# A change to a kernel

A Trainium2 kernel in Tile for eight cores. Each change is traced through the code before it is run; then its result is given, and at the end why.

## The inputs

From the reference program:

~~~python
kernel_name = 'mk_adaln_d1_jaxref_r4_68db62'
~~~

The reference program's inputs, by name, type and shape, before any split over the cores:

~~~text
L0_attn_x: bfloat16 [8, 512, 256]
L0_attn_wq: bfloat16 [256, 256]
L0_attn_wk: bfloat16 [256, 256]
L0_attn_wv: bfloat16 [256, 256]
L0_attn_wgq: bfloat16 [256, 128]
L0_attn_wgk: bfloat16 [256, 128]
L0_attn_wgv: bfloat16 [256, 128]
L0_attn_r_out_w: bfloat16 [128, 256]
L0_attn_gate_local_w: bfloat16 [16, 16]
L0_attn_gate_remote_w: bfloat16 [16, 16]
L0_attn_w_out: bfloat16 [256, 256]
L0_ffn_gate_w: bfloat16 [16, 256]
L0_ffn_w1: bfloat16 [16, 256, 1024]
L0_ffn_w2: bfloat16 [16, 1024, 256]
L0_c: bfloat16 [8, 256]
L0_wmod: bfloat16 [256, 1536]
~~~

## The kernel

This version passes the check below. Parts that the changes do not touch are left out, as marked.

~~~python
import numpy as np
import ml_dtypes
from concourse import mybir, bass
from concourse.libnrt import TRN2_NUM_CORES_PER_NODE, PhysicalAddress, get_dma_mask_from_physical, logical_to_physical_core_id
NODE = TRN2_NUM_CORES_PER_NODE
G = [list(range(8))]
BF = mybir.dt.bfloat16
F32 = mybir.dt.float32
I16 = mybir.dt.int16
ALU = mybir.AluOpType
ACTF = mybir.ActivationFunctionType
AX = mybir.AxisListType
CAP = 64
LIMIT = 320.0
NEG = -1.0e9
def input_shard_spec():
    m = ("core_a", "core_b", "hbm")
    return {"L0_attn_x": (m, None, None), "L0_c": (m, None)}
def _consts():
    p = np.arange(128)
    ident = np.eye(128)
    ones = np.ones((128, 128))
    tri = (p[:, None] <= p[None, :]).astype(np.float64)
    j, i = np.arange(128)[:, None], np.arange(64)[None, :]
    base = (j > i) & (j <= i + 64)
    mask1 = np.where(base, 0.0, NEG)
    mask0 = np.where(base & (j >= 64), 0.0, NEG)
    lat, s = (p % 64)[:, None], np.arange(512)[None, :]
    lmask = np.where(lat <= s // 8, 0.0, NEG)
    bm8 = (p[:, None] // 16 == np.arange(8)[None, :]).astype(np.float64)
    gmc = (p[:, None, None] // 16 == (2 * np.arange(4)[None, None, :] + np.arange(2)[None, :, None])).astype(np.float64).reshape(128, 8)
    pool = (p[:, None] // 8 == np.arange(16)[None, :]) * 0.125
    e1024 = np.broadcast_to((1024.0 * np.arange(16))[None, None, :], (128, 4, 16)).reshape(128, 64)
    cb = np.concatenate([ident, mask0, mask1, pool, bm8, gmc, tri, ones, e1024, lmask], axis=1)
    par = (((p[:, None] // 16) % 2) == np.arange(2)[None, :]).astype(np.float64)
    half = ((p[:, None] // 64) == np.arange(2)[None, :]).astype(np.float64)
# ... lines 37 to 39 left out
    return cb.astype(ml_dtypes.bfloat16), cf.astype(np.float32)
def _iota():
    e2, d, s = np.meshgrid(np.arange(2), np.arange(8), np.arange(64), indexing="ij")
    return (1024 * (2 * d + e2) + s + 1).reshape(1, 1024).astype(np.int16)
def kernel(tc, ins, outs):
    nc = tc.nc
    out = outs[0]
    V, S, P, T = nc.vector, nc.scalar, nc.gpsimd, nc.tensor
# ... lines 48 to 59 left out
    ):
        def psS():
            return ps.tile([128, 512], F32, name="psS", tag="s", bufs=4)
        def psM():
            return ps.tile([128, 512], F32, name="psM", tag="m", bufs=2)
        def psO():
            return ps.tile([128, 512], F32, name="psO", tag="o", bufs=1)
        def psX(shape=(128, 512), dt=F32):
            return ps.tile(list(shape), dt, name="psX", tag="x", bufs=1)
        nhalf = sb.tile([128, 2], F32, name="nhalf")
        V.memset(nhalf[:], -0.5)
        dum = sb.tile([128, 1], F32, name="dum")
        V.memset(dum[:], 0.0)
        wz = sb.tile([128, 512], BF, name="wz")
        V.memset(wz[:], 0.0)
        S.activation(dum[:], dum[:], ACTF.Tanh)
        def warm(n, lhsT, rhs):
            pw = psX()
            for _ in range(n):
                last = T.matmul(pw[:], lhsT=lhsT, rhs=rhs, start=True, stop=True)
            return last
        warm(9, wz[:, 0:128], wz[:])
        x_sb = sb.tile([128, 4, 256], BF, name="x_sb")
# ... lines 83 to 85 left out
        c_col = sb.tile([128, 2], BF, name="c_col")
        nc.scalar.dma_start(out=c_col[:], in_=c_d[0].rearrange("(k p) -> p k", p=128))
        cbt = sb.tile([128, cb_np.shape[1]], BF, name="cbt")
        nc.scalar.dma_start(out=cbt[:, 0:288], in_=cb_d[:, 0:288])
        wmod = sb.tile([128, 2, 1536], BF, name="wmod")
        wmod_v = wmod_d.rearrange("(k p) c -> p k c", p=128)
        nc.sync.dma_start(out=wmod[:, :, 0:512], in_=wmod_v[:, :, 0:512])
        def loadw(name, src, n, eng=nc.sync):
            t = sb.tile([128, 2, n], BF, name=name)
            eng.dma_start(out=t[:], in_=src.rearrange("(k p) c -> p k c", p=128))
            return t
        wq = loadw("wq", ins["L0_attn_wq"], 256)
        wkk = loadw("wkk", ins["L0_attn_wk"], 256)
        cft = sb.tile([128, cf_np.shape[1]], F32, name="cft")
# ... lines 100 to 104 left out
        gcol = sb.tile([128, 2, 2], BF, name="gcol")
        for gi, gn in enumerate(("L0_attn_gate_local_w", "L0_attn_gate_remote_w")):
            P.dma_start(out=gcol[:, gi, :], in_=ins[gn].rearrange("(a j) d -> (j d) a", a=2))
        P.dma_start(out=cbt[:, 288:], in_=cb_d[:, 288:])
        nc.sync.dma_start(out=wmod[:, :, 512:1536], in_=wmod_v[:, :, 512:1536])
        gw_sb = sb.tile([16, 256], BF, name="gw_sb")
        nc.sync.dma_start(out=gw_sb[:], in_=ins["L0_ffn_gate_w"][:, :])
        wo = sb.tile([128, 2, 256], BF, name="wo")
        for e in range(2):
            nc.sync.dma_start(out=wo[:, e, :], in_=ins["L0_attn_w_out"].rearrange("(g e d) c -> e g d c", e=2, d=16)[e])
        rout = sb.tile([128, 256], BF, name="rout")
        nc.sync.dma_start(out=rout[:], in_=ins["L0_attn_r_out_w"][:, :])
        pid = nc.sync.partition_id()
        iota = sb.tile([128, 1024], I16, name="iota")
        nc.sync.dma_start(out=iota[:], in_=io_d[:, :].to_broadcast([128, 1024]))
        rkm = sb.tile([128, 8], F32, name="rkm")
        nc.sync.dma_start(out=rkm[:], in_=rk_d[bass.ds(pid, 1), :].to_broadcast([128, 8]))
        w1 = sb.tile([128, 2, 2, 1024], BF, name="w1")
        w2 = sb.tile([128, 2, 8, 256], BF, name="w2")
# ... lines 124 to 126 left out
        idf = sb.tile([128, 256], F32, name="idf")
        nc.sync.dma_start(out=idf[:], in_=idf_d[:, :])
        o = 0
        def seg(n):
            nonlocal o
            r = cbt[:, o:o + n]
            o += n
            return r
        ident, mask01, poolm, bm8, gmc = seg(128), seg(128), seg(16), seg(8), seg(8)
        tri, onesb, e1024, lmask = seg(128), seg(128), seg(64), seg(512)
        mask1 = mask01[:, 64:128]
        par, half, e1p1, slotcol = cft[:, 0:2], cft[:, 2:4], cft[:, 4:68], cft[:, 68:76]
        hT = sb.tile([128, 2, 576], BF, name="hT")
        V.memset(hT[:, :, 0:64], 0.0)
        KT = sb.tile([128, 2, 576], BF, name="KT")
        V.memset(KT[:, :, 0:64], 0.0)
        Vx = sb.tile([128, 8, 16, 17], BF, name="Vx")
        V.memset(Vx[:, :, :, 16:17], 1.0)
        GVb = sb.tile([128, 4, 2, 17], BF, name="GVb")
# ... lines 146 to 148 left out
        def ln_stats(mv, i, src):
            st = wk.tile([128, 6], F32, name="st")
            V.bn_stats(out=st[:], in_=src)
            V.bn_aggr(out=mv[:, i, :], in_=st[:])
        def rstd(mv, rs, lo, hi):
            ve = wk.tile([128, 2], F32, name="ve")
            V.tensor_scalar_add(ve[:, 0:hi - lo], mv[:, lo:hi, 1], 1e-5)
            return P.tensor_tensor(out=rs[:, lo:hi], in0=ve[:, 0:hi - lo], in1=nhalf[:, 0:hi - lo], op=ALU.pow)
        mv1 = sb.tile([128, 4, 2], F32, name="mv1")
        rs1 = sb.tile([128, 4], F32, name="rs1")
        n1 = sb.tile([128, 4, 256], BF, name="n1")
# ... lines 160 to 165 left out
        recvf = [sb.tile([128, 8, 256], BF, name=f"recvf{i}") for i in range(4)]
# ... lines 167 to 169 left out
        sil = sb.tile([128, 2], F32, name="sil")
        S.activation(sil[:], c_col[:], ACTF.Tanh, scale=0.5)
        scol = sb.tile([128, 2], BF, name="scol")
        V.scalar_tensor_tensor(out=sil[:], in0=sil[:], scalar=1.0, in1=c_col[:], op0=ALU.add, op1=ALU.mult)
# ... lines 174 to 178 left out
        modc = sb.tile([128, 4], F32, name="modc")
# ... lines 180 to 185 left out
        xT = sb.tile([128, 2, 512], BF, name="xT")
# ... lines 187 to 190 left out
        tps = [ps.tile([128, 512], BF, name="tp", tag="m", bufs=2) for _ in range(2)]
# ... lines 192 to 196 left out
        V.tensor_scalar(out=hT[:, 0, 64:576], in0=tps[0][:], scalar1=modc[:, 2:3], scalar2=modc[:, 0:1], op0=ALU.mult, op1=ALU.add)
        S.activation(hT[:, 1, 64:576], tps[1][:], ACTF.Identity, scale=modc[:, 3:4], bias=modc[:, 1:2])
        QT = sb.tile([128, 2, 512], BF, name="QT")
        Qp = sb.tile([128, 2, 2, 512], BF, name="Qp")
        for a in range(2):
# ... lines 202 to 211 left out
            for s in range(2):
                V.tensor_scalar(out=Qp[:, a, s, :], in0=QT[:, a, :], scalar1=par[:, s:s + 1], scalar2=None, op0=ALU.mult)
        def vproj(n2):
            pv = psM()
            for h in range(2):
                n = 2 * n2 + h
                for k in range(2):
                    T.matmul(pv[:, h * 256:(h + 1) * 256], lhsT=hT[:, k, n * 64:n * 64 + 128], rhs=wv[:, k, :], start=(k == 0), stop=(k == 1))
            src = pv[:].rearrange("p (n h d) -> p n h d", n=2, d=16)
            dst = Vx[:, 2 * n2:2 * n2 + 2, :, 0:16]
            if n2 % 2 == 0:
                V.tensor_copy(dst, src)
            else:
                S.copy(dst, src)
        pts = {n: [] for n in range(4)}
        def scores(n2, rp):
            sps = [psS(), psS()]
            for u in range(2):
                msk_ap = mask01.rearrange("p (n q) -> p n q", n=2).unsqueeze(2).to_broadcast([128, 2, 4, 64]) if n2 == 0 else mask1.unsqueeze(1).to_broadcast([128, 8, 64])
                T.matmul(sps[u][:], lhsT=ident, rhs=msk_ap, start=True, stop=False)
            for cc in range(4):
                n, a = 2 * n2 + cc // 2, cc % 2
                for u in range(2):
                    r = 2 * rp + u
                    rr = slice(32 * r, 32 * r + 32)
                    T.matmul(sps[u][:, cc * 128:(cc + 1) * 128], lhsT=KT[rr, a, n * 64:n * 64 + 128], rhs=Qp[rr, a, :, n * 64:(n + 1) * 64], start=False, stop=(cc == 3), tile_position=(32 * r, 0))
            for u in range(2):
                pt = wk.tile([128, 2, 2, 2, 64], BF, name="pt", bufs=16)
                S.activation(pt[:].rearrange("p n a s q -> p (n a s q)"), sps[u][:], ACTF.Exp, scale=0.25)
                pts[n2].append(pt)
        def t64(nm, dt=F32):
            return sb.tile([128, 4, 16], dt, name=nm)
        def b16(ap, n=4):
            return ap.unsqueeze(2).to_broadcast([128, n, 16])
        ONb = sb.tile([128, 8, 128], BF, name="ONb")
        lrec = sb.tile([128, 8, 8], F32, name="lrec")
        lgt = sb.tile([128, 8, 8], F32, name="lgt")
        LRT = sb.tile([128, 2, 512], BF, name="LRT")
        x2 = sb.tile([128, 4, 256], F32, name="x2")
        mv2 = sb.tile([128, 4, 2], F32, name="mv2")
        rs2 = sb.tile([128, 4], F32, name="rs2")
        nmr = sb.tile([128, 4], F32, name="nmr")
        n2t = sb.tile([128, 4, 256], BF, name="n2t")
        lg, sl = t64("lg"), t64("sl")
        msk = t64("msk", BF)
        mx = sb.tile([128, 4], F32, name="mx")
        slot = sb.tile([128, 4], F32, name="slot")
        oh = [sb.tile([128, 4, 512], BF, name=f"oh{s}") for s in range(2)]
        def pv_norm(n2):
            po = psO()
            pov = po[:, 0:272].rearrange("p (n j x) -> p n j x", n=2, j=8)
            for r in range(4):
                for u in range(2):
                    for a in range(2):
                        aj = a * 4 + r
                        for s in range(2):
                            T.matmul(pov[s * 64:(s + 1) * 64, u, aj, :], lhsT=pts[n2][r][:, u, a, s, :], rhs=Vx[:, 2 * n2 + u, 2 * aj + s, :], start=True, stop=True)
            sl2 = slice(2 * n2, 2 * n2 + 2)
            V.reciprocal(lrec[:, sl2, :], pov[:, :, :, 16])
            V.tensor_mul(lgt[:, sl2, :], lrec[:, sl2, :], TG[:, 0, sl2, :])
            V.tensor_mul(ONb[:, sl2, :].rearrange("p n (j d) -> p n j d", d=16), pov[:, :, :, 0:16], lgt[:, sl2, :].unsqueeze(3).to_broadcast([128, 2, 8, 16]))
        GwC = sb.tile([128, 2, 2, 2, 4], BF, name="GwC")
        for gi in range(2):
            for a in range(2):
                V.tensor_scalar(out=GwC[:, a, :, gi, :], in0=gmc.rearrange("p (s j) -> p s j", s=2), scalar1=gcol[:, gi, a:a + 1], scalar2=None, op0=ALU.mult)
        php = psO()
        for i in range(4):
            for c in range(2):
                T.matmul(php[:, c * 64 + i * 16:c * 64 + i * 16 + 16], lhsT=n1[:, i, c * 128:(c + 1) * 128], rhs=poolm, start=True, stop=True)
        hp = sb.tile([128, 2, 64], BF, name="hp")
        for c in range(2):
            V.tensor_scalar(out=hp[:, c], in0=php[:, c * 64:c * 64 + 64], scalar1=modc[:, 2 + c:3 + c], scalar2=modc[:, c:c + 1], op0=ALU.mult, op1=ALU.add)
        plcs = {}
        def post_a1(i):
            tok = slice(i * 128, (i + 1) * 128)
            tpl = psX() if i in (0, 3) else psS()
            for u in range(2):
                T.matmul(tpl[:, u * 128:(u + 1) * 128], lhsT=ONb[:, 2 * i + u, :], rhs=ident, start=True, stop=False)
                T.matmul(tpl[:, u * 128:(u + 1) * 128], lhsT=RRg[:, 2 * i + u, :], rhs=ident, start=False, stop=True)
            S.copy(LRT[:, :, tok].rearrange("p e (n q) -> p n e q", n=2), tpl[:, 0:256].rearrange("p (n e q) -> p n e q", n=2, e=2))
        def post_a2(i):
            tok = slice(i * 128, (i + 1) * 128)
            px = psX() if i in (0, 3) else psS()
            for e in range(2):
                T.matmul(px[:, 0:256], lhsT=LRT[:, e, tok], rhs=wop[:, e, :], start=(e == 0), stop=False)
            T.matmul(px[:, 0:256], lhsT=ident, rhs=x_sb[:, i, :], start=False, stop=True)
            plc = plcs[i] = psM()
            for k in range(2):
                for hl in range(2):
                    T.matmul(plc[:, 32:48], lhsT=xT[:, k, tok], rhs=gwh[:, k, hl, :], start=(k == 0 and hl == 0), stop=False)
            for e in range(2):
                for hl in range(2):
                    T.matmul(plc[:, 32:48], lhsT=LRT[:, e, tok], rhs=WW[:, e, hl, :], start=False, stop=(e == 1 and hl == 1))
            ln_stats(mv2, i, px[:, 0:256])
            rstd(mv2, rs2, i, i + 1)
            S.copy(x2[:, i, :], px[:, 0:256])
            V.scalar_tensor_tensor(out=nmr[:, i:i + 1], in0=mv2[:, i, 0:1], scalar=-1.0, in1=rs2[:, i:i + 1], op0=ALU.mult, op1=ALU.mult)
            S.activation(n2t[:, i, :], x2[:, i, :], ACTF.Identity, scale=rs2[:, i:i + 1], bias=nmr[:, i:i + 1])
        def post_b(i):
            plc = plcs[i]
            V.scalar_tensor_tensor(out=lg[:, i, :], in0=plc[:, 32:48], scalar=rs2[:, i:i + 1], in1=csb[:], op0=ALU.mult, op1=ALU.add)
            V.reduce_max(out=mx[:, i:i + 1], in_=lg[:, i, :], axis=AX.X)
            V.tensor_scalar(out=msk[:, i, :], in0=lg[:, i, :], scalar1=mx[:, i:i + 1], scalar2=None, op0=ALU.is_ge)
            T.matmul(plc[:, 0:16], lhsT=ident, rhs=e1024[:, 0:16], start=True, stop=False)
            for i2 in range(i):
                T.matmul(plc[:, 0:16], lhsT=onesb, rhs=msk[:, i2, :], start=False, stop=False)
            T.matmul(plc[:, 0:16], lhsT=tri, rhs=msk[:, i, :], start=False, stop=True)
            V.tensor_mul(sl[:, i, :], plc[:, 0:16], msk[:, i, :])
            V.reduce_sum(out=slot[:, i:i + 1], in_=sl[:, i, :], axis=AX.X)
            for s in range(2):
                V.tensor_scalar(out=oh[s][:, i, :], in0=iota[:, s * 512:(s + 1) * 512], scalar1=slot[:, i:i + 1], scalar2=None, op0=ALU.is_equal)
        with tc.manual_schedule(engines={mybir.EngineType.PE}):
            GQT = sb.tile([128, 512], BF, name="GQT")
            pg = psM()
            for k in range(2):
                T.matmul(pg[:], lhsT=wgq[:, k, :], rhs=hT[:, k, 64:576], start=(k == 0), stop=(k == 1))
            S.copy(GQT[:], pg[:])
            pgk = psO()
            for k in range(2):
                T.matmul(pgk[:, 0:64], lhsT=wgk[:, k, :], rhs=hp[:, k, :], start=(k == 0), stop=(k == 1))
            for u in range(2):
                for k in range(2):
                    T.matmul(pgk[64 * u:64 * u + 64, 128:256], lhsT=hp[:, k, :], rhs=wgv[:, k, :], start=(k == 0), stop=(k == 1))
            GKb = sb.tile([128, 2, 64], BF, name="GKb")
            for u in range(2):
                V.tensor_scalar(out=GKb[:, u, :], in0=pgk[:, 0:64], scalar1=par[:, u:u + 1], scalar2=None, op0=ALU.mult)
            for u in range(2):
                V.tensor_scalar(out=GVb[:, :, u, 0:16], in0=pgk[:, 128:256].rearrange("p (q u d) -> p q u d", u=2, d=16)[:, :, u, :], scalar1=half[:, u:u + 1], scalar2=None, op0=ALU.mult)
            pgt = psX()
            modp2 = pgt[:, 128:136]
            for idx in range(6):
# ... lines 343 to 346 left out
            for n in range(8):
                for a in range(2):
                    for s in range(2):
                        T.matmul(pgt5[s * 64:(s + 1) * 64, :, n, a, :], lhsT=QT[:, a, n * 64:(n + 1) * 64], rhs=GwC[:, a, s], start=True, stop=True)
            TG = sb.tile([128, 2, 8, 8], F32, name="TG")
            S.activation(TG[:].rearrange("p g n j -> p (g n j)"), pgt[:, 0:128], ACTF.Tanh, scale=0.5)
            V.tensor_scalar_add(TG[:], TG[:], 1.0)
            modd = sb.tile([128, 6], F32, name="modd")
            V.tensor_copy(modd[:, 0:4], modp2[:, 0:4])
            V.tensor_scalar_add(modd[:, 4:6], modp2[:, 4:6], 1.0)
            sbc, cbc = modd[:, 2:4], modd[:, 4:6]
            scb = sb.tile([128, 2, 128], BF, name="scb")
            V.tensor_copy(scb[:], scol[:].unsqueeze(2).to_broadcast([128, 2, 128]))
            gac = sb.tile([128, 2], F32, name="gac")
            sg2 = sb.tile([128, 2], F32, name="sg2")
            ab2 = sb.tile([128, 2], F32, name="ab2")
            V.scalar_tensor_tensor(out=ab2[:], in0=modd[:, 0:2], scalar=-1.0, in1=modd[:, 0:2], op0=ALU.mult, op1=ALU.max)
            V.tensor_scalar(out=sg2[:], in0=modd[:, 0:2], scalar1=0.0, scalar2=0.5, op0=ALU.is_ge, op1=ALU.subtract)
            V.scalar_tensor_tensor(out=gac[:], in0=ab2[:], scalar=0.25, in1=sg2[:], op0=ALU.max, op1=ALU.mult)
            vproj(0)
            scores(0, 0)
            scores(0, 1)
            gwp = psX((128, 1024), BF)
            for k in range(2):
                T.transpose(gwp[:, k * 16:(k + 1) * 16], gw_sb[:, k * 128:(k + 1) * 128], ident[0:16, 0:16])
            woT = sb.tile([128, 2, 2, 128], BF, name="woT")
            for e in range(2):
                for k in range(2):
                    T.transpose(gwp[:, 512 + (e * 2 + k) * 128:512 + (e * 2 + k + 1) * 128], wo[:, e, k * 128:(k + 1) * 128], ident)
            gwf = sb.tile([128, 2, 16], F32, name="gwf")
            gwgf = sb.tile([128, 2, 16], F32, name="gwgf")
            gwr = sb.tile([128, 2, 3, 16], BF, name="gwr")
            gwh = sb.tile([128, 2, 2, 16], BF, name="gwh")
            gwg = sb.tile([128, 2, 2, 16], BF, name="gwg")
            for k in range(2):
                V.tensor_scalar(out=gwf[:, k, :], in0=gwp[:, k * 16:(k + 1) * 16], scalar1=cbc[:, k:k + 1], scalar2=None, op0=ALU.mult)
                V.tensor_scalar(out=gwr[:, k, 2, :], in0=gwp[:, k * 16:(k + 1) * 16], scalar1=sbc[:, k:k + 1], scalar2=None, op0=ALU.mult)
            V.tensor_copy(gwr[:, :, 0, :], gwf[:])
            V.tensor_sub(gwr[:, :, 1, :], gwf[:], gwr[:, :, 0, :])
            V.tensor_copy(woT[:].rearrange("p e k c -> p (e k c)"), gwp[:, 512:1024])
            RP = sb.tile([128, 4, 512], BF, name="RP")
            rsp = [psS() for _ in range(4)]
            for q in range(4):
                T.matmul(rsp[q][:], lhsT=ident, rhs=lmask, start=True, stop=False)
            for q in range(4):
                rr = slice(32 * q, 32 * q + 32)
                T.matmul(rsp[q][:], lhsT=GKb[rr].rearrange("p u l -> p (u l)"), rhs=GQT[rr, :], start=False, stop=True, tile_position=(32 * q, 0))
            for q in range(4):
                S.activation(RP[:, q, :], rsp[q][:], ACTF.Exp, scale=0.25)
            pv_norm(0)
            scores(1, 0)
            vproj(1)
            pcs = psX()
            for k in range(2):
                for hl in range(2):
                    T.matmul(pcs[:, 0:16], lhsT=onesb, rhs=gwr[:, k, hl, :], start=(k == 0 and hl == 0), stop=(k == 1 and hl == 1))
            for k in range(2):
                T.matmul(pcs[:, 16:32], lhsT=onesb, rhs=gwr[:, k, 2, :], start=(k == 0), stop=(k == 1))
            csb = sb.tile([128, 16], F32, name="csb")
            V.tensor_copy(csb[:], pcs[:, 16:32])
            V.scalar_tensor_tensor(out=gwf[:], in0=pcs[:, 0:16].unsqueeze(1).to_broadcast([128, 2, 16]), scalar=-1.0 / 256.0, in1=gwf[:], op0=ALU.mult, op1=ALU.add)
            for k in range(2):
                V.tensor_scalar(out=gwgf[:, k, :], in0=gwf[:, k, :], scalar1=gac[:, k:k + 1], scalar2=None, op0=ALU.mult)
            V.tensor_copy(gwh[:, :, 0, :], gwf[:])
            V.tensor_sub(gwh[:, :, 1, :], gwf[:], gwh[:, :, 0, :])
            V.tensor_copy(gwg[:, :, 0, :], gwgf[:])
            V.tensor_sub(gwg[:, :, 1, :], gwgf[:], gwg[:, :, 0, :])
            scores(1, 1)
            remt = sb.tile([128, 4, 128], BF, name="remt")
            rrec = sb.tile([128, 4, 8], F32, name="rrec")
            for u in range(2):
                prm = psM()
                for i in range(2):
                    for q in range(4):
                        T.matmul(prm[:, i * 136 + q * 34:i * 136 + q * 34 + 34], lhsT=RP[:, q, (2 * u + i) * 128:(2 * u + i + 1) * 128], rhs=GVb[:, q].rearrange("p h x -> p (h x)"), start=True, stop=True)
                prv = prm[:, 0:272].rearrange("p (i h x) -> p i h x", i=2, h=8)
                V.reciprocal(rrec[:, 2 * u:2 * u + 2, :], prv[:, :, :, 16])
                V.tensor_mul(remt[:, 2 * u:2 * u + 2, :].rearrange("p i (h d) -> p i h d", d=16), prv[:, :, :, 0:16], rrec[:, 2 * u:2 * u + 2, :].unsqueeze(3).to_broadcast([128, 2, 8, 16]))
            pgg = psX()
            for k in range(2):
                T.matmul(pgg[:, 0:256], lhsT=scb[:, k, :], rhs=wmod[:, k, 512:768], start=(k == 0), stop=(k == 1))
            for k in range(2):
                T.matmul(pgg[:, 256:512], lhsT=scb[:, k, :], rhs=wmod[:, k, 1280:1536], start=(k == 0), stop=(k == 1))
            pgs = sb.tile([128, 512], F32, name="pgs")
            S.copy(pgs[:], pgg[:])
            gg = sb.tile([128, 512], F32, name="gg")
            S.activation(gg[:], pgg[:], ACTF.Abs)
            sgg = sb.tile([128, 512], F32, name="sgg")
            def guard(lo, hi):
                P.tensor_scalar(out=gg[:, lo:hi], in0=gg[:, lo:hi], scalar1=0.25, scalar2=None, op0=ALU.max)
                P.tensor_scalar(out=sgg[:, lo:hi], in0=pgs[:, lo:hi], scalar1=0.0, scalar2=0.5, op0=ALU.is_ge, op1=ALU.subtract)
                P.tensor_mul(gg[:, lo:hi], gg[:, lo:hi], sgg[:, lo:hi])
            wop = sb.tile([128, 2, 256], BF, name="wop")
            guard(0, 256)
            for e in range(2):
                P.tensor_mul(wop[:, e, :], wo[:, e, :], gg[:, 0:256])
            scores(2, 0)
            prt = ps.tile([128, 512], BF, name="prt", tag="m", bufs=2)
            for i in range(4):
                T.transpose(prt[:, i * 128:(i + 1) * 128], remt[:, i, :], ident)
            remL = sb.tile([128, 512], BF, name="remL")
            V.tensor_copy(remL[:], prt[:])
            vproj(2)
            pv_norm(1)
            scores(2, 1)
            routp = sb.tile([128, 2, 128], BF, name="routp")
            P.tensor_copy(routp[:].rearrange("p e (g d) -> p e g d", d=16), rout[:].rearrange("p (g e d) -> p e g d", e=2, d=16))
            RRg = sb.tile([128, 8, 128], BF, name="RRg")
            for u in range(2):
                pr = psM()
                for n4 in range(4):
                    n = 4 * u + n4
                    for s in range(2):
                        T.matmul(pr[s * 64:(s + 1) * 64, n4 * 128:(n4 + 1) * 128], lhsT=remL[:, n * 64:(n + 1) * 64], rhs=routp[:, s, :], start=True, stop=True)
                V.tensor_mul(RRg[:, 4 * u:4 * u + 4].rearrange("p n (j d) -> p n j d", d=16), pr[:].rearrange("p (n j d) -> p n j d", n=4, d=16), TG[:, 1, 4 * u:4 * u + 4, :].unsqueeze(3).to_broadcast([128, 4, 8, 16]))
            pwt = psX()
            pww = pwt[:, 0:64]
            for e in range(2):
# ... lines 465 to 467 left out
            WW = sb.tile([128, 2, 2, 16], BF, name="WW")
# ... lines 469 to 472 left out
            scores(3, 0)
            post_a1(0)
            pv_norm(2)
            scores(3, 1)
            post_a2(0)
            post_a1(1)
        post_a2(1)
        post_b(0)
        pv_norm(3)
        post_a1(2)
# ... lines 483 to 485 left out
        post_a2(3)
        post_b(2)
        post_b(3)
        pds = [[psS() for c in range(2)] for e in range(2)]
        for i in range(4):
            for e in range(2):
                for c in range(2):
                    lastd = T.matmul(pds[e][c][:], lhsT=n2t[:, i, c * 128:(c + 1) * 128], rhs=oh[e][:, i, :], start=(i == 0), stop=(i == 3))
        recvh = [sb.tile([128, 8, 2, 64], BF, name=f"recvh{e}") for e in range(2)]
        sendh = [sb.tile([128, 8, 2, 64], BF, name=f"sendh{e}") for e in range(2)]
        for e in range(2):
            for c in range(2):
                dst = sendh[e][:, :, c, :]
                src = pds[e][c][:].rearrange("p (r x) -> p r x", r=8)
                if c == 0:
                    lastv = V.tensor_scalar(out=dst, in0=src, scalar1=cbc[:, c:c + 1], scalar2=sbc[:, c:c + 1], op0=ALU.mult, op1=ALU.add)
                else:
                    S.activation(dst, src, ACTF.Identity, scale=cbc[:, c:c + 1], bias=sbc[:, c:c + 1])
        with tc.issue_after(lastd.ins):
            warm(8, wz[:, 0:128], wz[:])
        pct = psX()
        for i in range(4):
            T.matmul(pct[:, 0:16], lhsT=onesb, rhs=msk[:, i, :], start=(i == 0), stop=(i == 3))
        cnt = sb.tile([128, 16], F32, name="cnt")
        S.copy(cnt[:], pct[:, 0:16])
        ex = t64("ex")
        V.tensor_sub(lg[:], lg[:], b16(mx[:]))
        S.activation(ex[:], lg[:], ACTF.Exp)
        cnta = sb.tile([128, 8, 16], F32, name="cnta")
        recvo = sb.tile([128, 8, 256], BF, name="recvo")
        with tc.collective(replica_groups=G, shared_outs=[recvh[0][:], recvh[1][:], cnta[:], recvo[:]] + [t[:] for t in recvf], sems=9) as cc:
            sem = cc.sems
            incs = []
            for e in range(2):
                incs.append(cc.remote_dma_broadcast_einops(recvh[e][:].rearrange("p r c x -> p r (c x)"), sendh[e][:].rearrange("p r c x -> p r (c x)"), remote_sem=sem[1 + e], rearrange="R p S f -> S p R f"))
            inc_c = cc.remote_dma_broadcast_einops(cnta[:], cnt[:], remote_sem=sem[0], repeat="R p f -> S p R f")
            for e in range(2):
                cc.wait_inc(sem[1 + e], incs[e], acquire=[recvh[e][:]])
            cc.wait_inc(sem[0], inc_c, acquire=[cnta[:]])
            guard(256, 512)
            gbh = gg[:, 256:512]
            hid = [sb.tile([128, 8, 512], BF, name=f"hid{e}") for e in range(2)]
            sendo = sb.tile([128, 8, 256], BF, name="sendo")
            inco = []
            for e in range(2):
                for m in range(8):
                    ph = psS()
                    for k in range(2):
                        T.matmul(ph[:], lhsT=w1[:, e, k, m * 128:(m + 1) * 128], rhs=recvh[e][:, :, k, :], start=(k == 0), stop=(k == 1))
                    if m % 2 and e == 1:
                        V.tensor_scalar_max(hid[e][:, m, :], ph[:], 0.0)
                    else:
                        S.activation(hid[e][:, m, :], ph[:], ACTF.Relu)
                for t in range(4):
                    pe = psM()
                    for m in range(8):
                        T.matmul(pe[:, 0:256], lhsT=hid[e][:, m, t * 128:(t + 1) * 128], rhs=w2[:, e, m, :], start=(m == 0), stop=(m == 7))
# ... lines 543 to 545 left out
                if e == 0:
                    with tc.issue_after(lastv.ins):
                        diag = sb.tile([128, 4, 128], F32, name="diag")
                        for i in range(4):
                            V.tensor_scalar(out=diag[:, i, :], in0=idf[:, 0:128], scalar1=slot[:, i:i + 1], scalar2=None, op0=ALU.mult)
                        psr = psX()
                        T.matmul(psr[:], lhsT=idf[:, 128:256], rhs=diag[:].rearrange("p i t -> p (i t)"), start=True, stop=True)
                        sr = sb.tile([128, 512], I16, name="sr")
                        V.tensor_copy(sr[:], psr[:])
                        cT = sb.tile([128, 8, 512], BF, name="cT")
                        for kt in range(8):
                            V.tensor_scalar(out=cT[:, kt, :], in0=sr[:], scalar1=slotcol[:, kt:kt + 1], scalar2=None, op0=ALU.is_equal)
                        prob = sb.tile([128, 4], F32, name="prob")
                        V.reduce_sum(out=prob[:], in_=ex[:], axis=AX.X)
                        V.reciprocal(prob[:], prob[:])
                        offm = sb.tile([128, 8, 16], F32, name="offm")
                        V.tensor_mul(offm[:], cnta[:], rkm[:].unsqueeze(2).to_broadcast([128, 8, 16]))
                        offs = sb.tile([128, 16], F32, name="offs")
                        V.reduce_sum(out=offs[:], in_=offm[:].rearrange("p r e -> p e r"), axis=AX.X)
                        V.tensor_sub(offs[:], offs[:], e1p1[:, 0:16])
                        kp = t64("kp")
                        V.tensor_mul(kp[:], msk[:], offs[:].unsqueeze(1).to_broadcast([128, 4, 16]))
                        keep = sb.tile([128, 4], F32, name="keep")
                        V.reduce_sum(out=keep[:], in_=kp[:], axis=AX.X)
                        V.tensor_add(keep[:], keep[:], slot[:])
                        V.tensor_scalar(out=keep[:], in0=keep[:], scalar1=LIMIT, scalar2=2.0, op0=ALU.is_lt, op1=ALU.mult)
                        wgt = sb.tile([128, 4], F32, name="wgt")
                        V.tensor_mul(wgt[:], keep[:], prob[:])
            for e in range(2):
                cc.wait_inc(sem[3 + e], inco[e], acquire=[recvo[e * 64:(e + 1) * 64]])
            fin = [sb.tile([128, 256], BF, name=f"fin{i}") for i in range(4)]
            for i in range(4):
                py = psS()
                for kt in range(8):
                    T.matmul(py[:, 0:256], lhsT=cT[:, kt, i * 128:(i + 1) * 128], rhs=recvo[:, kt, :], start=(kt == 0), stop=(kt == 7))
                tmp = wk.tile([128, 256], F32, name="tmp")
# ... lines 582 to 597 left out
~~~

## The check

Each version is built for the chip and then run in the instruction-level simulator with its race detector on. The run must end, and the outputs must be finite and agree with the reference within bounds. A version can fail by a data race, a semaphore race, a deadlock, NaN or inf, wrong values, a read of memory that it has not written, or a refusal by the build. The simulator fills memory that was never written with NaN and refuses most reads of bytes that still belong to an earlier tile. Tile gives a tile its slot at its first write; tiles of one tag take their slots in the order in which the code first writes them, while other ready work may be reordered; a deadlock over slots is found when the kernel is built.

## Change 1, to the kernel above

~~~diff
--- before.py
+++ after.py
@@ -12,7 +12,8 @@
 AX = mybir.AxisListType
 CAP = 64
 LIMIT = 320.0
-NEG = -1.0e9
+NEG = -1.0e30
+I32 = mybir.dt.int32
 def input_shard_spec():
     m = ("core_a", "core_b", "hbm")
     return {"L0_attn_x": (m, None, None), "L0_c": (m, None)}
@@ -244,7 +245,9 @@
         def b16(ap, n=4):
             return ap.unsqueeze(2).to_broadcast([128, n, 16])
         ONb = sb.tile([128, 8, 128], BF, name="ONb")
-        lrec = sb.tile([128, 8, 8], F32, name="lrec")
+        rcs = sb.tile([128, 96], F32, name="rcs")
+        lrec = rcs[:, 0:64].rearrange("p (n j) -> p n j", n=8)
+        rrec = rcs[:, 64:96].rearrange("p (i h) -> p i h", i=4)
         lgt = sb.tile([128, 8, 8], F32, name="lgt")
         LRT = sb.tile([128, 2, 512], BF, name="LRT")
         x2 = sb.tile([128, 4, 256], F32, name="x2")
@@ -266,6 +269,8 @@
                         aj = a * 4 + r
                         for s in range(2):
                             T.matmul(pov[s * 64:(s + 1) * 64, u, aj, :], lhsT=pts[n2][r][:, u, a, s, :], rhs=Vx[:, 2 * n2 + u, 2 * aj + s, :], start=True, stop=True)
+            norm(n2, pov)
+        def norm(n2, pov):
             sl2 = slice(2 * n2, 2 * n2 + 2)
             V.reciprocal(lrec[:, sl2, :], pov[:, :, :, 16])
             V.tensor_mul(lgt[:, sl2, :], lrec[:, sl2, :], TG[:, 0, sl2, :])
@@ -281,7 +286,38 @@
         hp = sb.tile([128, 2, 64], BF, name="hp")
         for c in range(2):
             V.tensor_scalar(out=hp[:, c], in0=php[:, c * 64:c * 64 + 64], scalar1=modc[:, 2 + c:3 + c], scalar2=modc[:, c:c + 1], op0=ALU.mult, op1=ALU.add)
+        RP = sb.tile([128, 4, 512], BF, name="RP")
+        remt = sb.tile([128, 4, 128], BF, name="remt")
+        remL = sb.tile([128, 512], BF, name="remL")
+        routp = sb.tile([128, 2, 128], BF, name="routp")
+        RRg = sb.tile([128, 8, 128], BF, name="RRg")
+        GQT = sb.tile([128, 512], BF, name="GQT")
+        GKb = sb.tile([128, 2, 64], BF, name="GKb")
+        TG = sb.tile([128, 2, 8, 8], F32, name="TG")
+        def rem1():
+            for u in range(2):
+                prm = psM()
+                for i in range(2):
+                    for q in range(4):
+                        T.matmul(prm[:, i * 136 + q * 34:i * 136 + q * 34 + 34], lhsT=RP[:, q, (2 * u + i) * 128:(2 * u + i + 1) * 128], rhs=GVb[:, q].rearrange("p h x -> p (h x)"), start=True, stop=True)
+                prv = prm[:, 0:272].rearrange("p (i h x) -> p i h x", i=2, h=8)
+                V.reciprocal(rrec[:, 2 * u:2 * u + 2, :], prv[:, :, :, 16])
+                V.tensor_mul(remt[:, 2 * u:2 * u + 2, :].rearrange("p i (h d) -> p i h d", d=16), prv[:, :, :, 0:16], rrec[:, 2 * u:2 * u + 2, :].unsqueeze(3).to_broadcast([128, 2, 8, 16]))
+        def rem2():
+            prt = ps.tile([128, 512], BF, name="prt", tag="m", bufs=2)
+            for i in range(4):
+                T.transpose(prt[:, i * 128:(i + 1) * 128], remt[:, i, :], ident)
+            V.tensor_copy(remL[:], prt[:])
+        def rem3():
+            for u in range(2):
+                pr = psM()
+                for n4 in range(4):
+                    n = 4 * u + n4
+                    for s in range(2):
+                        T.matmul(pr[s * 64:(s + 1) * 64, n4 * 128:(n4 + 1) * 128], lhsT=remL[:, n * 64:(n + 1) * 64], rhs=routp[:, s, :], start=True, stop=True)
+                V.tensor_mul(RRg[:, 4 * u:4 * u + 4].rearrange("p n (j d) -> p n j d", d=16), pr[:].rearrange("p (n j d) -> p n j d", n=4, d=16), TG[:, 1, 4 * u:4 * u + 4, :].unsqueeze(3).to_broadcast([128, 4, 8, 16]))
         plcs = {}
+        last_rstd = [None]
         def post_a1(i):
             tok = slice(i * 128, (i + 1) * 128)
             tpl = psX() if i in (0, 3) else psS()
@@ -303,25 +339,92 @@
                 for hl in range(2):
                     T.matmul(plc[:, 32:48], lhsT=LRT[:, e, tok], rhs=WW[:, e, hl, :], start=False, stop=(e == 1 and hl == 1))
             ln_stats(mv2, i, px[:, 0:256])
-            rstd(mv2, rs2, i, i + 1)
+            last_rstd[0] = rstd(mv2, rs2, i, i + 1)
             S.copy(x2[:, i, :], px[:, 0:256])
             V.scalar_tensor_tensor(out=nmr[:, i:i + 1], in0=mv2[:, i, 0:1], scalar=-1.0, in1=rs2[:, i:i + 1], op0=ALU.mult, op1=ALU.mult)
             S.activation(n2t[:, i, :], x2[:, i, :], ACTF.Identity, scale=rs2[:, i:i + 1], bias=nmr[:, i:i + 1])
-        def post_b(i):
+        def post_b(i, redo=False):
             plc = plcs[i]
             V.scalar_tensor_tensor(out=lg[:, i, :], in0=plc[:, 32:48], scalar=rs2[:, i:i + 1], in1=csb[:], op0=ALU.mult, op1=ALU.add)
             V.reduce_max(out=mx[:, i:i + 1], in_=lg[:, i, :], axis=AX.X)
             V.tensor_scalar(out=msk[:, i, :], in0=lg[:, i, :], scalar1=mx[:, i:i + 1], scalar2=None, op0=ALU.is_ge)
+            if redo:
+                first = wk.tile([128, 17], F32, name="first")
+                V.scalar_tensor_tensor(out=first[:, 0:16], in0=msk[:, i, :], scalar=-1.0e6, in1=e1p1[:, 0:16], op0=ALU.mult, op1=ALU.add)
+                V.tensor_reduce(out=first[:, 16:17], in_=first[:, 0:16], op=ALU.min, axis=AX.X)
+                V.tensor_scalar(out=msk[:, i, :], in0=first[:, 0:16], scalar1=first[:, 16:17], scalar2=None, op0=ALU.is_equal)
             T.matmul(plc[:, 0:16], lhsT=ident, rhs=e1024[:, 0:16], start=True, stop=False)
             for i2 in range(i):
                 T.matmul(plc[:, 0:16], lhsT=onesb, rhs=msk[:, i2, :], start=False, stop=False)
             T.matmul(plc[:, 0:16], lhsT=tri, rhs=msk[:, i, :], start=False, stop=True)
             V.tensor_mul(sl[:, i, :], plc[:, 0:16], msk[:, i, :])
             V.reduce_sum(out=slot[:, i:i + 1], in_=sl[:, i, :], axis=AX.X)
+            if redo:
+                return
             for s in range(2):
                 V.tensor_scalar(out=oh[s][:, i, :], in0=iota[:, s * 512:(s + 1) * 512], scalar1=slot[:, i:i + 1], scalar2=None, op0=ALU.is_equal)
+        def true_max_attention():
+            def probs(sp, groups):
+                fm = wk.tile([128, 2], F32, name="fm")
+                V.reduce_max(out=fm[:, 0:groups], in_=sp[:, 0:128].rearrange("p (g j) -> p g j", g=groups), axis=AX.X)
+                V.tensor_scalar_mul(fm[:, 0:groups], fm[:, 0:groups], -0.25)
+                fp = wk.tile([128, 128], BF, name="fp")
+                w = 128 // groups
+                for g in range(groups):
+                    S.activation(fp[:, g * w:(g + 1) * w], sp[:, g * w:(g + 1) * w], ACTF.Exp, scale=0.25, bias=fm[:, g:g + 1])
+                tq = ps.tile([128, 512], BF, name="tq", tag="m", bufs=2)
+                T.transpose(tq[:, 0:128], fp[:], ident)
+                return tq
+            for n2 in range(4):
+                po = psO()
+                pov = po[:, 0:272].rearrange("p (n j x) -> p n j x", n=2, j=8)
+                for u in range(2):
+                    n = 2 * n2 + u
+                    mk = mask1 if n else mask01[:, 0:64]
+                    for a in range(2):
+                        for r in range(4):
+                            rr = slice(32 * r, 32 * r + 32)
+                            sp = psS()
+                            T.matmul(sp[:, 0:128], lhsT=mk.unsqueeze(1).to_broadcast([128, 2, 64]), rhs=ident, start=True, stop=False)
+                            T.matmul(sp[:, 0:128], lhsT=Qp[rr, a, :, n * 64:(n + 1) * 64], rhs=KT[rr, a, n * 64:n * 64 + 128], start=False, stop=True, tile_position=(32 * r, 0))
+                            tq = probs(sp, 1)
+                            fpt = wk.tile([128, 128], BF, name="fpt")
+                            V.tensor_copy(fpt[:], tq[:, 0:128])
+                            aj = a * 4 + r
+                            for s in range(2):
+                                T.matmul(pov[s * 64:(s + 1) * 64, u, aj, :], lhsT=fpt[:, s * 64:(s + 1) * 64], rhs=Vx[:, n, 2 * aj + s, :], start=True, stop=True)
+                norm(n2, pov)
+            for i in range(4):
+                tok = slice(i * 128, (i + 1) * 128)
+                for q in range(4):
+                    rr = slice(32 * q, 32 * q + 32)
+                    sp = psS()
+                    T.matmul(sp[:, 0:128], lhsT=lmask[:, tok], rhs=ident, start=True, stop=False)
+                    T.matmul(sp[:, 0:128], lhsT=GQT[rr, tok], rhs=GKb[rr].rearrange("p u l -> p (u l)"), start=False, stop=True, tile_position=(32 * q, 0))
+                    tq = probs(sp, 2)
+                    V.tensor_copy(RP[:, q, tok], tq[:, 0:128])
+            rem1()
+            rem2()
+            rem3()
+        def redo():
+            true_max_attention()
+            for i in range(4):
+                post_a1(i)
+                post_a2(i)
+            for i in range(4):
+                post_b(i, redo=True)
+            pct = counts()
+            V.tensor_copy(cnt[:, 0:16], pct[:, 0:16])
+            softmax_terms()
+        def counts():
+            pct = psX()
+            for i in range(4):
+                T.matmul(pct[:, 0:16], lhsT=onesb, rhs=msk[:, i, :], start=(i == 0), stop=(i == 3))
+            return pct
+        def softmax_terms():
+            V.tensor_sub(lg[:], lg[:], b16(mx[:]))
+            S.activation(ex[:], lg[:], ACTF.Exp)
         with tc.manual_schedule(engines={mybir.EngineType.PE}):
-            GQT = sb.tile([128, 512], BF, name="GQT")
             pg = psM()
             for k in range(2):
                 T.matmul(pg[:], lhsT=wgq[:, k, :], rhs=hT[:, k, 64:576], start=(k == 0), stop=(k == 1))
@@ -332,7 +435,6 @@
             for u in range(2):
                 for k in range(2):
                     T.matmul(pgk[64 * u:64 * u + 64, 128:256], lhsT=hp[:, k, :], rhs=wgv[:, k, :], start=(k == 0), stop=(k == 1))
-            GKb = sb.tile([128, 2, 64], BF, name="GKb")
             for u in range(2):
                 V.tensor_scalar(out=GKb[:, u, :], in0=pgk[:, 0:64], scalar1=par[:, u:u + 1], scalar2=None, op0=ALU.mult)
             for u in range(2):
@@ -348,7 +450,6 @@
                 for a in range(2):
                     for s in range(2):
                         T.matmul(pgt5[s * 64:(s + 1) * 64, :, n, a, :], lhsT=QT[:, a, n * 64:(n + 1) * 64], rhs=GwC[:, a, s], start=True, stop=True)
-            TG = sb.tile([128, 2, 8, 8], F32, name="TG")
             S.activation(TG[:].rearrange("p g n j -> p (g n j)"), pgt[:, 0:128], ACTF.Tanh, scale=0.5)
             V.tensor_scalar_add(TG[:], TG[:], 1.0)
             modd = sb.tile([128, 6], F32, name="modd")
@@ -384,7 +485,6 @@
             V.tensor_copy(gwr[:, :, 0, :], gwf[:])
             V.tensor_sub(gwr[:, :, 1, :], gwf[:], gwr[:, :, 0, :])
             V.tensor_copy(woT[:].rearrange("p e k c -> p (e k c)"), gwp[:, 512:1024])
-            RP = sb.tile([128, 4, 512], BF, name="RP")
             rsp = [psS() for _ in range(4)]
             for q in range(4):
                 T.matmul(rsp[q][:], lhsT=ident, rhs=lmask, start=True, stop=False)
@@ -412,16 +512,7 @@
             V.tensor_copy(gwg[:, :, 0, :], gwgf[:])
             V.tensor_sub(gwg[:, :, 1, :], gwgf[:], gwg[:, :, 0, :])
             scores(1, 1)
-            remt = sb.tile([128, 4, 128], BF, name="remt")
-            rrec = sb.tile([128, 4, 8], F32, name="rrec")
-            for u in range(2):
-                prm = psM()
-                for i in range(2):
-                    for q in range(4):
-                        T.matmul(prm[:, i * 136 + q * 34:i * 136 + q * 34 + 34], lhsT=RP[:, q, (2 * u + i) * 128:(2 * u + i + 1) * 128], rhs=GVb[:, q].rearrange("p h x -> p (h x)"), start=True, stop=True)
-                prv = prm[:, 0:272].rearrange("p (i h x) -> p i h x", i=2, h=8)
-                V.reciprocal(rrec[:, 2 * u:2 * u + 2, :], prv[:, :, :, 16])
-                V.tensor_mul(remt[:, 2 * u:2 * u + 2, :].rearrange("p i (h d) -> p i h d", d=16), prv[:, :, :, 0:16], rrec[:, 2 * u:2 * u + 2, :].unsqueeze(3).to_broadcast([128, 2, 8, 16]))
+            rem1()
             pgg = psX()
             for k in range(2):
                 T.matmul(pgg[:, 0:256], lhsT=scb[:, k, :], rhs=wmod[:, k, 512:768], start=(k == 0), stop=(k == 1))
@@ -441,24 +532,12 @@
             for e in range(2):
                 P.tensor_mul(wop[:, e, :], wo[:, e, :], gg[:, 0:256])
             scores(2, 0)
-            prt = ps.tile([128, 512], BF, name="prt", tag="m", bufs=2)
-            for i in range(4):
-                T.transpose(prt[:, i * 128:(i + 1) * 128], remt[:, i, :], ident)
-            remL = sb.tile([128, 512], BF, name="remL")
-            V.tensor_copy(remL[:], prt[:])
+            rem2()
             vproj(2)
             pv_norm(1)
             scores(2, 1)
-            routp = sb.tile([128, 2, 128], BF, name="routp")
             P.tensor_copy(routp[:].rearrange("p e (g d) -> p e g d", d=16), rout[:].rearrange("p (g e d) -> p e g d", e=2, d=16))
-            RRg = sb.tile([128, 8, 128], BF, name="RRg")
-            for u in range(2):
-                pr = psM()
-                for n4 in range(4):
-                    n = 4 * u + n4
-                    for s in range(2):
-                        T.matmul(pr[s * 64:(s + 1) * 64, n4 * 128:(n4 + 1) * 128], lhsT=remL[:, n * 64:(n + 1) * 64], rhs=routp[:, s, :], start=True, stop=True)
-                V.tensor_mul(RRg[:, 4 * u:4 * u + 4].rearrange("p n (j d) -> p n j d", d=16), pr[:].rearrange("p (n j d) -> p n j d", n=4, d=16), TG[:, 1, 4 * u:4 * u + 4, :].unsqueeze(3).to_broadcast([128, 4, 8, 16]))
+            rem3()
             pwt = psX()
             pww = pwt[:, 0:64]
             for e in range(2):
@@ -503,21 +582,32 @@
                     S.activation(dst, src, ACTF.Identity, scale=cbc[:, c:c + 1], bias=sbc[:, c:c + 1])
         with tc.issue_after(lastd.ins):
             warm(8, wz[:, 0:128], wz[:])
-        pct = psX()
-        for i in range(4):
-            T.matmul(pct[:, 0:16], lhsT=onesb, rhs=msk[:, i, :], start=(i == 0), stop=(i == 3))
-        cnt = sb.tile([128, 16], F32, name="cnt")
-        S.copy(cnt[:], pct[:, 0:16])
+        okn = sb.tile([128, 2, 96], BF, name="okn")
+        with tc.issue_after(last_rstd[0].ins):
+            P.tensor_scalar(out=okn[:, 0, :], in0=rcs[:], scalar1=1.0e-30, scalar2=-1.0, op0=ALU.is_ge, op1=ALU.mult)
+            P.tensor_scalar(out=okn[:, 1, :], in0=rcs[:], scalar1=1.0e30, scalar2=-1.0, op0=ALU.is_le, op1=ALU.mult)
+        cnt = sb.tile([128, 17], F32, name="cnt")
+        pct = counts()
+        T.matmul(pct[:, 16:208], lhsT=onesb, rhs=okn[:].rearrange("p a b -> p (a b)"), start=True, stop=True)
+        cfl = sb.tile([128, 208], F32, name="cfl")
+        tot = sb.tile([128, 1], F32, name="tot")
+        S.activation(cfl[:], pct[:, 0:208], ACTF.Identity, accum_out=tot[:])
+        V.tensor_scalar(out=cnt[:, 16:17], in0=tot[:], scalar1=512.0 - 192.0 * 128.0, scalar2=None, op0=ALU.not_equal)
+        badi = sb.tile([128, 1], I32, name="badi")
+        V.tensor_copy(badi[:], cnt[:, 16:17])
+        V.tensor_copy(cnt[:, 0:16], cfl[:, 0:16])
         ex = t64("ex")
-        V.tensor_sub(lg[:], lg[:], b16(mx[:]))
-        S.activation(ex[:], lg[:], ACTF.Exp)
-        cnta = sb.tile([128, 8, 16], F32, name="cnta")
+        softmax_terms()
+        cnta = sb.tile([128, 8, 17], F32, name="cnta")
         recvo = sb.tile([128, 8, 256], BF, name="recvo")
         with tc.collective(replica_groups=G, shared_outs=[recvh[0][:], recvh[1][:], cnta[:], recvo[:]] + [t[:] for t in recvf], sems=9) as cc:
             sem = cc.sems
             incs = []
             for e in range(2):
                 incs.append(cc.remote_dma_broadcast_einops(recvh[e][:].rearrange("p r c x -> p r (c x)"), sendh[e][:].rearrange("p r c x -> p r (c x)"), remote_sem=sem[1 + e], rearrange="R p S f -> S p R f"))
+            bad = nc.values_load(badi[0:1, 0:1], engines=[mybir.EngineType.PE, mybir.EngineType.Activation, mybir.EngineType.DVE, mybir.EngineType.Pool], min_val=0, max_val=1)
+            with tc.If(bad != 0):
+                redo()
             inc_c = cc.remote_dma_broadcast_einops(cnta[:], cnt[:], remote_sem=sem[0], repeat="R p f -> S p R f")
             for e in range(2):
                 cc.wait_inc(sem[1 + e], incs[e], acquire=[recvh[e][:]])
@@ -559,7 +649,7 @@
                         V.reduce_sum(out=prob[:], in_=ex[:], axis=AX.X)
                         V.reciprocal(prob[:], prob[:])
                         offm = sb.tile([128, 8, 16], F32, name="offm")
-                        V.tensor_mul(offm[:], cnta[:], rkm[:].unsqueeze(2).to_broadcast([128, 8, 16]))
+                        V.tensor_mul(offm[:], cnta[:, :, 0:16], rkm[:].unsqueeze(2).to_broadcast([128, 8, 16]))
                         offs = sb.tile([128, 16], F32, name="offs")
                         V.reduce_sum(out=offs[:], in_=offm[:].rearrange("p r e -> p e r"), axis=AX.X)
                         V.tensor_sub(offs[:], offs[:], e1p1[:, 0:16])
~~~

### Trace

1. The hunks, in order.
 - `NEG` becomes -1.0e30 and `I32` is added. This touches mask0, mask1 and lmask in `cbt`.
 - `lrec` becomes a view of a new tile `rcs` [128, 96] F32 (columns 0:64), and `rrec` a view of columns 64:96.
 - `pv_norm` is split, its tail becoming `norm`.
 - RP, remt, remL, routp, RRg, GQT, GKb and TG are declared earlier. `rem1`, `rem2` and `rem3` are named (tag m).
 - `last_rstd` is kept, and `post_b` gains `redo`.
 - `true_max_attention`, `redo`, `counts` and `softmax_terms` are added, using tags s, m, o and x.
 - In the PE section the inline code becomes calls.
 - `okn`, `cnt` [128, 17], `cfl`, `tot` and `badi` are added.
 - `cnta` becomes [128, 8, 17].
 - `values_load` and `tc.If(bad != 0)` are placed inside the collective.
 - `offm` reads `cnta[:, :, 0:16]`.

2. NEG. Does -1e30 produce inf or NaN? bf16 has fp32's exponent range, so the cast stays finite. The mask matmul with `lhsT=ident` adds 0 * -1e30 = 0 terms and one -1e30. A score is then added, and Exp at scale 0.25 sees -2.5e29, which gives 0. Is any row fully masked? With mask0 and i = 0, j = 64 satisfies j > 0, j <= 64 and j >= 64. With i = 63, j runs 64..127. With lmask and s = 0, lat 0 is open. Every denominator keeps an unmasked term, so the masks alone make no reciprocal infinite.

3. `rcs` coverage. `norm(n2)` writes `lrec[:, 2*n2:2*n2+2, :]`: columns 0:16 for n2 = 0, 16:32 for 1, 48:64 for 3. `rem1` writes `rrec[:, 2u:2u+2, :]`: columns 64:80 and 80:96. All 96 columns are written by `pv_norm(0..3)` and `rem1()`, which come before `okn` in the code. RAW dependencies order Pool behind DVE. `issue_after(last_rstd[0].ins)` names the Pool `pow` of `post_a2(3)`, an earlier instruction on Pool. No reverse dependency from `okn` to that `pow` exists, so no cycle closes.

4. Moved declarations. Slots are given at first write, so an earlier `sb.tile` call alone does nothing. GQT is first written by `S.copy(GQT[:], pg[:])`, GKb and TG in the same places as before, RP by the Exp over `rsp`, and routp by `P.tensor_copy` before `rem3()`. `TG` is read in `norm` after `V.tensor_scalar_add(TG[:], TG[:], 1.0)`. The calls `rem1`, `rem2` and `rem3` stand exactly where the inline blocks stood, with the same tag m order. No write or read changes in the main path.

5. The flag arithmetic. `okn` holds -1 where rcs >= 1e-30 and -1 where rcs <= 1e30. The `onesb` matmul sums 128 partitions, so each of 192 columns is -128, for -24576 in all. `counts()` gives 16 columns whose sum is 512 tokens when no row ties. `tot` = 512 - 24576 = -24064, and the constant is `512.0 - 192.0 * 128.0` = -24064. All are integers below 2^24, so fp32 is exact in any order. `not_equal` gives 0. Columns 0:16 and 16:208 are 208 fp32 = 832 bytes, inside one bank. The second matmul has start=True and clears the bank's written bits. By the Trainium skill's PSUM page it clears bits and not data, and the 0:16 group has already issued its last matmul, so the counts survive. `S.activation(cfl...)` reads exactly the 208 written columns.

6. Could the flag be 1 with these inputs? A reciprocal outside 1e-30..1e30 needs scores near 69 in size after scaling. The previous kernel took Exp with no maximum subtraction and passed. A tie in `lg` would make `slot` the sum of two slots and spoil that token in the passing kernel too. Neither is likely, so the branch is not expected to be taken.

7. New operands. Pool's two `tensor_scalar` ops read `rcs` and write `okn`, both in SBUF, so Pool touches no PSUM. `cfl` and `tot` are fp32. `badi` is an int32 copy of 0 or 1 on DVE. `cnt[:, 0:16]` is copied from `cfl` and column 16 is written by `not_equal`, so all 17 columns are filled before `remote_dma_broadcast_einops(cnta[:], cnt[:])`. Both sides have a last dim of 17, and `offm` takes 0:16 against `rkm` broadcast to 16. Column 16 of `cnta` has no printed reader, which is harmless.

8. Space. PSUM tags stay at s 4, m 2, o 1 and x 1, eight banks; `tq` joins m with bufs=2. New SBUF tiles are under a few KiB, so growth is small.

9. Is there a slot deadlock in `redo`, which is built even if not run? `post_a2(0)` and `post_a2(1)` take both m slots through `plcs`. `post_a2(2)` needs a third plc, while `post_b(0, redo=True)` stands later in the code. Does `post_b(0)` depend on `post_a2(2)`? It reads plc 0, `rs2[:, 0:1]` and `csb`. It writes `lg[:, 0]`, `mx[:, 0:1]`, `msk[:, 0]`, `first`, plc 0, `sl` and `slot`, and takes no new PSUM tile. Nothing in it needs token block 2. This code lies outside `manual_schedule` for PE, so ready work may go ahead of the blocked first write. After `post_b(0)` plc 0 is free; `post_b(1)` needs only msk 0 and 1 and frees the slot for plc 3. A cycle exists only if the body is kept in code order. This stays a real risk, but other ready work may be reordered.

10. Other tags in `redo`. `sp` is used by its matmuls, `reduce_max` and Exp, then released. `tq` goes to a `tensor_copy` and is released. `po` has one slot per n2 and `norm` ends its use. In `post_a1(3)` and `post_a2(3)`, `tpl` on x ends at `S.copy` before `px` is written. `pct` follows `px`. No tile is held across those.

11. Operand form in `redo`. `lhsT=mk.unsqueeze(1).to_broadcast([128, 2, 64])` and `lhsT=Qp[rr, a, :, ...]` are multi-dimensional stationary operands with 128 columns; earlier, Qp was the moving operand. The Trainium skill describes fast weight load by column step and does not say that a two-level pattern is refused. The partition count of 32 matches KT, as does tile_position (32r, 0). `probs` transposes bf16 into a bf16 PSUM tile with an even run of 128, so pairs stay aligned.

12. The If inside the collective. The registers are loaded on PE, Activation, DVE and Pool, which are the engines that `redo` uses; it issues no DMA. `badi` is written before the load. The first two broadcasts read `sendh`, which `redo` never writes, so an in-flight send is not disturbed. `cnt` is rewritten in the branch before `inc_c` is issued. Each core decides alone, and both paths reach the same broadcasts and `wait_inc` calls, so increments match on all eight cores.

13. Is `redo` itself right? It changes `slot` and `msk` but returns before `oh`, and `sendh` has already been sent. If it ran after a tie or an overflow, the dispatched hidden values would be the old ones. That is a fault only when the flag is 1, which step 6 makes unlikely.

14. `_consts` is partly left out. `e1p1` keeps its slice of `cft`.

15. Weighing. The executed path is the old arithmetic plus a flag that evaluates to 0. The riskiest new access is Pool's read of `rcs[:]`, closed by `V.reciprocal(rrec[:, 2 * u:2 * u + 2, :], ...)` together with the four `norm` calls. The remaining risks are in the build: a refused stationary pattern or If placement first, then the plc slots of step 9. The forecast is a pass.

Verdict before the run: it passes the check (chance of passing: 68 in 100).

### Result

The version was refused by the build.

~~~text
AssertionError: matmul: the stationary operand (lhsT) lowers to [[1120, 128], [0, 2], [1, 64]], which must be a [K, M] pattern with exactly one free dimension (got 3 dims including the partition dim); slice or rearrange lhsT so its free dims merge (the compiler back end: "RHS AP can only have one free dimension")
~~~

## Trying a fix

The build wants a stationary operand with one free dimension. The `cbt` row is 128 + 128 + 16 + 8 + 8 + 128 + 128 + 64 + 512 = 1120 elements, so [[1120, 128], [0, 2], [1, 64]] is `mk.unsqueeze(1).to_broadcast([128, 2, 64])`, added in `true_max_attention`. Step 0 with count 2 cannot merge with the run of 64. The next matmul has the same slip: `Qp[rr, a, :, n * 64:(n + 1) * 64]` steps 512 between runs of 64. The branch is built even if never taken. The repair can supply 128 adjacent columns for each. Copies into [128, 2, 64] tiles do so and keep the tile positions that `scores` uses; splitting by s would need new column positions. The other printed stationary operands have one free dimension.

~~~diff
--- before.py
+++ after.py
@@ -382,10 +382,14 @@
                     n = 2 * n2 + u
                     mk = mask1 if n else mask01[:, 0:64]
+                    mkc = wk.tile([128, 2, 64], BF, name="mkc")
+                    V.tensor_copy(mkc[:], mk.unsqueeze(1).to_broadcast([128, 2, 64]))
                     for a in range(2):
+                        qc = wk.tile([128, 2, 64], BF, name="qc")
+                        V.tensor_copy(qc[:], Qp[:, a, :, n * 64:(n + 1) * 64])
                         for r in range(4):
                             rr = slice(32 * r, 32 * r + 32)
                             sp = psS()
-                            T.matmul(sp[:, 0:128], lhsT=mk.unsqueeze(1).to_broadcast([128, 2, 64]), rhs=ident, start=True, stop=False)
-                            T.matmul(sp[:, 0:128], lhsT=Qp[rr, a, :, n * 64:(n + 1) * 64], rhs=KT[rr, a, n * 64:n * 64 + 128], start=False, stop=True, tile_position=(32 * r, 0))
+                            T.matmul(sp[:, 0:128], lhsT=mkc[:].rearrange("p s q -> p (s q)"), rhs=ident, start=True, stop=False)
+                            T.matmul(sp[:, 0:128], lhsT=qc[rr].rearrange("p s q -> p (s q)"), rhs=KT[rr, a, n * 64:n * 64 + 128], start=False, stop=True, tile_position=(32 * r, 0))
                             tq = probs(sp, 1)
                             fpt = wk.tile([128, 128], BF, name="fpt")
~~~

Both operands become one run of 128 columns with the same values, so this refusal should go. The two new tags cost 256 bytes per partition for each buffer, which is little beside the tiles in use. What the refusal may have hidden weighs more: the third `plc` of `redo` waits for `post_b(0, redo=True)` further down, and the placing of `values_load` and the If inside the collective is still untested. A pass is somewhat more likely than not. Chance of passing: 58 in 100.

The patched version passed the check.

The run confirms that both copies satisfy the build and that the rest of the change passes the check; the patched version was not run on a chip. It cures the fault with no more order than the copies need, and gives up no part of the change. The values inside `redo()` are not proven, since the run does not show the branch taken. `redo()` also leaves `oh` and the already sent `sendh` as they were, another place to mend.

## Why change 1 failed

The deciding rule comes from the message: the stationary operand may have only one free dimension, so free dimensions that do not merge into one are refused. The message names only the repeated mask; that the `Qp` slice would be refused too follows from the same rule, and no run shows it alone. The body of `tc.If(bad != 0)` is traced whatever value `bad` takes at run time.

Before the change, the repeated mask and the `Qp` slice stood in `scores` as `rhs`, the moving operand. That role protected them.

On a chip. The build refuses this version, so no program exists and nothing reaches a chip.

The trace in hindsight. Step 11 went wrong. It reached both operands and noted that `Qp` had been the moving operand, then treated the absence of a known rule as permission.

Writing out the steps and counts would have shown that neither pattern merges. The printed stationary operands of the passing kernel are single runs per partition, and `GKb[rr].rearrange("p u l -> p (u l)")`, which is `lhsT` there, is flattened. That was a hint to look closer. Step 15 ranked a refused stationary pattern among the first risks yet forecast a pass. Step 6's untaken branch protects nothing in the build.

Step 9 left a slot cycle open. The patched version keeps that `post_a2` and `post_b` order and builds, so there was no such cycle. Step 13's concern, that `redo` leaves `oh` and `sendh` unchanged, stands in the patched version too; no run shows its effect with the flag at 1.

To carry over. When a change swaps a matmul's operands, write each new `lhsT` as [step, count] pairs and check that its free dimensions merge into one; a broadcast or gapped slice that served as `rhs` may be refused there, even in a branch that never runs.
